# Rework of the second FFN projection's tail: weight-residual split shared between GpSimd and VectorE, expert-output rounding moved to VectorE, last combine done in fp32

A Trainium2 kernel in raw Bass, reviewed for correctness before it was run.

## The reference

~~~python
import numpy as np
import jax
import jax.numpy as jnp
def _softmax(x, axis=-1):
    return jax.nn.softmax(x, axis=axis)
def _gelu(x):
    return jax.nn.gelu(x, approximate=True)
def _silu(x):
    return jax.nn.silu(x)
def _sigmoid(x):
    return jax.nn.sigmoid(x)
def _layernorm(x, axis=-1, eps=1e-05):
    m = jnp.mean(x, axis=axis, keepdims=True)
    v = jnp.var(x, axis=axis, keepdims=True)
    return (x - m) / jnp.sqrt(v + eps)
def _scatter_add(tgt, idx, src, axis=0):
    return tgt.at[idx].add(src)
def _segment_sum(src, seg, n):
    return jax.ops.segment_sum(src, seg, n)
kernel_name = 'mk_adaln_ffn_d1_seqx_r4_637a3e'
def setup_inputs(seed: int=0):
    np.random.seed(seed)
    _w = jnp.asarray
    def _rec_inputs():
        import jax
        import jax.numpy as jnp
        _rk = jax.random.key(seed)
        x = -0.000125 + 0.9999 * jax.random.normal(jax.random.fold_in(_rk, 1), (32, 64, 256), jnp.float32)
        _lenS = 64 - jax.random.randint(jax.random.fold_in(_rk, 7), (32,), 0, max(1, 64 // 4) + 1, jnp.int32)
        _lenS2 = 64 - jax.random.randint(jax.random.fold_in(_rk, 8), (32,), 0, max(1, 64 // 4) + 1, jnp.int32)
        cond_1024 = jax.random.uniform(jax.random.fold_in(_rk, 11), (32, 256), jnp.float32, 0.0, 0.999927)
        return (x, cond_1024)
    x, cond_1024 = _rec_inputs()
    def _L0_cond_setup():
        import jax, jax.numpy as jnp
        import numpy as np
        DT = 0.001
        key = jax.random.key(seed)
        k1, k2 = jax.random.split(key)
        inputs = jax.random.normal(k1, (16, 512, 256), dtype=jnp.float32)
        initial_state = jax.random.uniform(k2, (16, 256), dtype=jnp.float32)
        return {'inputs': inputs, 'initial_state': initial_state}
    _L0_cond_all = _L0_cond_setup()
    _L0_cond_in = {k: v for k, v in _L0_cond_all.items() if k in ()}
    del _L0_cond_all
    def _L0_ffn_setup():
        import jax, jax.numpy as jnp
        import numpy as np
        HID, FFN, E, K = (256, 1024, 8, 2)
        CAP_FACTOR = 1.25
        key = jax.random.key(seed)
        k1, k2, k3, k4 = jax.random.split(key, 4)
        B, T = (4, 512)
        x = jax.random.normal(k1, (B, T, HID), dtype=jnp.float32)
        router_w = jax.random.normal(k2, (E, HID), dtype=jnp.float32) * 0.02
        w1 = jax.random.normal(k3, (E, HID, FFN), dtype=jnp.float32) * 0.02
        w2 = jax.random.normal(k4, (E, FFN, HID), dtype=jnp.float32) * 0.02
        return {'x': x, 'router_w': router_w, 'w1': w1, 'w2': w2}
    _L0_ffn_all = _L0_ffn_setup()
    _L0_ffn_in = {k: v for k, v in _L0_ffn_all.items() if k in ('router_w', 'w1', 'w2')}
    del _L0_ffn_all
    return {'x': x, 'cond_1024': cond_1024, 'L0_ffn_router_w': _L0_ffn_in['router_w'], 'L0_ffn_w1': _L0_ffn_in['w1'], 'L0_ffn_w2': _L0_ffn_in['w2']}
def reference(x, cond_1024, L0_ffn_router_w, L0_ffn_w1, L0_ffn_w2):
    import jax
    import jax.numpy as jnp
    def _L0_cond_ref(inputs, initial_state):
        import jax, jax.numpy as jnp
        import numpy as np
        DT = 0.001
        rates = jax.nn.relu(inputs) * DT
        c = initial_state[:, None, :] + jnp.cumsum(rates, axis=1)
        fl = jnp.floor(c)
        prev = jnp.concatenate([jnp.floor(initial_state)[:, None, :], fl[:, :-1, :]], axis=1)
        spikes = fl - prev
        return spikes / DT
    def _L0_ffn_ref(x, router_w, w1, w2):
        import jax, jax.numpy as jnp
        import numpy as np
        HID, FFN, E, K = (256, 1024, 8, 2)
        CAP_FACTOR = 1.25
        B, T, H = x.shape
        N = B * T
        x_flat = x.reshape(N, H)
        C = max(1, int(CAP_FACTOR * N / E * K))
        logits = x_flat @ router_w.T
        probs = jax.nn.softmax(logits, axis=-1)
        top_v, top_i = jax.lax.top_k(probs, K)
        top_v = top_v / jnp.sum(top_v, axis=-1, keepdims=True)
        out = jnp.zeros_like(x_flat)
        for k in range(K):
            eid = top_i[:, k]
            gate = top_v[:, k]
            onehot = jax.nn.one_hot(eid, E, dtype=jnp.int32)
            pos = jnp.take_along_axis(jnp.cumsum(onehot, axis=0), eid[:, None], axis=1)[:, 0] - 1
            keep = pos < C
            slot = jnp.where(keep, eid * C + pos, E * C)
            buf = jnp.zeros((E * C + 1, H), dtype=x.dtype).at[slot].add(x_flat * keep[:, None].astype(x.dtype))
            expert_in = buf[:E * C].reshape(E, C, H)
            h = jax.nn.gelu(jnp.einsum('ech,ehf->ecf', expert_in, w1), approximate=False)
            y = jnp.einsum('ecf,efh->ech', h, w2)
            tok = y.reshape(E * C, H)[jnp.minimum(slot, E * C - 1)]
            out = out + tok * (gate * keep.astype(x.dtype))[:, None]
        return out.reshape(B, T, H)
    x = x + _L0_ffn_ref(_L0_cond_ref(x, cond_1024), L0_ffn_router_w, L0_ffn_w1, L0_ffn_w2)
    return x
_drawn_inputs = setup_inputs
def setup_inputs(seed=0):
    import zlib
    import numpy as np
    out = dict(_drawn_inputs(seed))
    spreads = {}
    factors = {}
    for name, (base, spread) in spreads.items():
        noise = np.random.default_rng([zlib.crc32(name.encode()), seed]).standard_normal(out[name].shape)
        drawn = base * np.exp(spread * noise) if base else spread * noise
        out[name] = jnp.asarray(drawn.astype(out[name].dtype))
    for name, factor in factors.items():
        out[name] = (out[name] * factor).astype(out[name].dtype)
    return out
~~~

## The kernel before

This version passed the check below.

Parts that the change does not touch are left out, as marked.

~~~python
from contextlib import ExitStack
import concourse.bass as bass
import numpy as np
from concourse import mybir
F32 = mybir.dt.float32
F32R = mybir.dt.float32r
BF16 = mybir.dt.bfloat16
I32 = mybir.dt.int32
U32 = mybir.dt.uint32
ALU = mybir.AluOpType
ACT = mybir.ActivationFunctionType
AX_X = mybir.AxisListType.X
P = 128
DT = np.float32(0.001)
SPIKE = float(np.float32(1.0) / DT)
TOP_K = 2
CAP_FACTOR = 1.25
HALF_ULP = 2.0 ** -25
RUN_MAX = 0.49
FAR = 4096.0
def adaln_ffn_kernel(nc, x, cond, router_w, w1, w2, out):
    B, T, H = x.shape
    E, _, FFN = w1.shape
    N = B * T
    TILES = N // P
    BPT = P // T
    KC = H // P
    FC = FFN // P
    CAP = max(1, int(CAP_FACTOR * N / E * TOP_K))
    ST = 2
    SLOTS = ST * P
    PAIRS = P
    EVENTS = P
    JM = 8
    D = E // 2
    INFO = PAIRS + JM + 2
    X_MAX = RUN_MAX / (T * float(DT)) - 0.05
    PARTS = ((0, 10), (10, TILES))
    WARM_START = 8
    WARM = (3, 3, 1)
    POOL_TILES = 1
    XG = TILES // 2
    GW = 2 * H
# ... lines 44 to 47 left out
    with ExitStack() as ctx:
        def sb(name, shape, dt=F32):
            return ctx.enter_context(nc.sbuf_tensor(name, shape, dt))
        def psum(name, shape, dt=F32):
            return ctx.enter_context(nc.psum_tensor(name, shape, dt))
        def sem(name):
            return ctx.enter_context(nc.semaphore(name))
# ... lines 55 to 84 left out
        RING = 4
        rate = sb("rate", [P, RING, 2, H])
        theta_tok = sb("theta_tok", [P, TILES, H])
        XW = H + 4
# ... lines 89 to 126 left out
        PI = 4
# ... lines 128 to 140 left out
        WR = 4
# ... lines 142 to 159 left out
        NV = 1 + 1 + ST + 1 + 2 * ST * E
# ... lines 161 to 186 left out
        GQ = 4
        NQ = TILES // GQ
        V = 28
# ... lines 190 to 235 left out
        shift_set = sem("shift_set")
        exps = sem("exps")
        chose = sem("chose")
        ranked = sem("ranked")
        routes = sem("routes")
        placed = sem("placed")
        maps_set = sem("maps_set")
        info_set2 = sem("info_set2")
        mapped = sem("mapped")
        info_out = sem("info_out")
        map_out = sem("map_out")
        w2_hi_set = sem("w2_hi_set")
        w2_lo_set = sem("w2_lo_set")
        h_lo_set = sem("h_lo_set")
        y_hi_set = sem("y_hi_set")
        y_lo_set = sem("y_lo_set")
        combined = sem("combined")
        out_set = sem("out_set")
        y_ready = sem("y_ready")
        few_in = sem("few_in")
        indexed = sem("indexed")
        pair_mm = sem("pair_mm")
        paired = sem("paired")
        w1_in = [sem(f"w1_in{i}") for i in range(D)]
        h_ready = sem("h_ready")
        h_done = sem("h_done")
        y_set = sem("y_set")
        added = sem("added")
        summed_up = sem("summed_up")
# ... lines 265 to 285 left out
        CUM = [bank[i] for i in range(3)]
        DIF = [bank[3 + i] for i in range(3)]
        TH = [bank[6 + i] for i in range(2)]
# ... lines 289 to 298 left out
        MAP = [bank[i][:, 0:INFO] for i in (0, 1, 6, 7)]
        OUT = [bank[t][:, 0:H] for t in range(ST)]
        HID = [[bank[2], bank[3]], [bank[4], bank[5]]]
        Y = [bank[6][:, 0:H], bank[7][:, 0:H]]
        CH = FC // 2
        warmed = sem("warmed")
        warm_set = sem("warm_set")
        csum = bank[0][:, 0:KC * P].rearrange("p (k n) -> p k n", k=KC)
        logit = bank[1][:, 0:E]
        rank_ps = bank[2][:, 0:TOP_K * E]
        total_ps = bank[3][:, 0:TOP_K * E]
        block = ctx.enter_context(nc.Block())
        @block.sync
        def _(sp):
            sp.dma_start(cond3[:, :], cond.unsqueeze(0).to_broadcast([3, B, H])).then_inc(small_in, 16)
            for g in range(XG):
                sp.dma_start(x_sb[:, 2 * g:2 * g + 2, :], x_tiles[:, 2 * g:2 * g + 2, :]).then_inc(x_in[g], 16)
            for e in range(E):
                if e >= WR:
                    sp.wait_ge(w2_lo_set, e - WR + 1)
                sp.dma_start(w2_sb[:, e % WR, :, :], w2[e].rearrange("(f p) c -> p f c", p=P)).then_inc(w2_in[e], 16)
                if e == 1:
                    for g in range(XG):
                        sp.wait_ge(x_in[g], 16)
                    sp.dma_start(out_tiles, x_sb[:, :, :]).then_inc(copied, 16)
            sp.wait_ge(copied, 16)
            sp.wait_ge(added, 16 * ST)
            sp.wait_ge(verdict_set, 1)
            with sp.If(sp.value_load(verdict[0:1, 0:1]) != P * NV):
                with sp.Fori(0, TILES) as j:
                    sp.wait_ge(g_rates, j + 1)
                    sp.dma_start(g_x[:, :], x_tiles[:, bass.ds(j, 1), :].rearrange("p a c -> p (a c)")).then_inc(gx_in, 16)
                with sp.Fori(0, E // 2) as pair:
                    for side in range(2):
                        e = pair * 2 + side
                        sp.wait_ge(y_mm, pair * (2 * NQ) + 1)
                        sp.dma_start(g_w1[:, side, :, :], w1[bass.ds(e, 1), :, :].rearrange("e (k p) f -> p (e k) f", p=P)).then_inc(w_in[side], 16)
                        sp.dma_start(g_w2[:, side, :, :], w2[bass.ds(e, 1), :, :].rearrange("e (k p) c -> p (e k) c", p=P)).then_inc(w_in[side], 16)
                sp.wait_ge(y_add, E * NQ * GQ + 1)
                sp.dma_start(out_tiles, g_acc[:, :, :]).then_inc(out_done, 16)
                sp.wait_ge(out_done, 16)
        @block.gpsimd
        def _(pool):
# ... lines 342 to 347 left out
            g.memset(ident[:, :], 0.0).then_inc(consts, 1)
            pool.wait_ge(consts, 5)
            for i in range(3):
                g.affine_select(out=ident3[i * B:(i + 1) * B, :], in_=ident3[i * B:(i + 1) * B, :],
                                compare_op=ALU.not_equal, fill=1.0, base=0, pattern=[[-1, B]],
                                channel_multiplier=1).then_inc(masks, 1)
            pool.wait_ge(masks, 3)
            for m in (cum_seq, cum_tile):
                g.affine_select(out=m[:, :], in_=m[:, :], compare_op=ALU.is_ge, fill=0.0, base=0,
                                pattern=[[1, P]], channel_multiplier=-1).then_inc(consts, 1)
            g.affine_select(out=step_seq[:, :], in_=step_seq[:, :], compare_op=ALU.not_equal, fill=1.0, base=0,
                            pattern=[[-1, P]], channel_multiplier=1).then_inc(consts, 1)
            pool.wait_ge(consts, 8)
            g.memset(cum_seq[0:T, T:P], 0.0).then_inc(masks, 1)
            g.affine_select(out=step_seq[:, :], in_=step_seq[:, :], compare_op=ALU.not_equal, fill=-1.0, base=1,
                            pattern=[[-1, P]], channel_multiplier=1).then_inc(consts, 1)
            pool.wait_ge(consts, 9)
            g.memset(step_seq[0:T, T:P], 0.0).then_inc(masks, 1)
            g.affine_select(out=ident[:, :], in_=ident[:, :], compare_op=ALU.not_equal, fill=1.0, base=0,
                            pattern=[[-1, P]], channel_multiplier=1).then_inc(masks, 1)
            def numbers(out, pattern, base=0, step=0):
                return g.iota(out, pattern, base=base, channel_multiplier=step,
                              allow_small_or_imprecise_dtypes=True)
            g.memset(zeros_b[:, :], 0.0).then_inc(masks, 1)
            numbers(slot1[:, :], [[1, SLOTS]], 1).then_inc(slot1_set, 1)
# ... lines 373 to 384 left out
            for e in range(E):
                g.memset(slot_map[:, :, e, INFO - 1:INFO], float(e % 2 * H) - FAR).then_inc(masks, 1)
            pool.wait_ge(consts, 10)
            g.memset(first_two[:, 0:1], 1.0).then_inc(masks, 1)
            g.memset(first_two[:, E + 1:E + 2], 1.0).then_inc(masks, 1)
            pool.wait_ge(slot1_set, 1)
            for k in range(KC):
                g.affine_select(out=key_diag[:, k, :], in_=slot1[:, k * P:(k + 1) * P], compare_op=ALU.is_equal,
                                fill=0.0, base=0, pattern=[[-1, P]], channel_multiplier=1).then_inc(masks, 1)
            for d in range(D):
                g.memset(w1_got[:, d, :], 0.0).then_inc(cleared, 1)
            pool.wait_ge(cleared, D)
            pool.wait_ge(slots_set, 2)
            for j in range(TILES - POOL_TILES, TILES):
                g.tensor_scalar(to_slot[:, j, :], slot1[:, :], slot_of[:, j:j + 1], None, ALU.is_equal).then_inc(slotted2, 1)
            def split_w2(e):
                pool.wait_ge(w2_hi_set, e + 1)
                g.tensor_tensor(w2_lo[:, e % 2, :, :], w2_sb[:, e % WR, :, :], w2_hi[:, e % 3, :, :],
                                ALU.subtract).then_inc(w2_lo_set, 1)
            def map_pairs(e):
                for t in range(ST):
                    ins = g.tensor_scalar(slot_map[:, t, e, 0:PAIRS], slot1[:, 0:PAIRS], pair_at[:, t, e:e + 1],
                                          None, ALU.is_equal)
                ins.then_inc(pairs_mapped, 1)
            def gather(d):
                pool.wait_ge(indexed, d + 1)
                g.indirect_dma_start(
                    out=w1_got[:, d, :], out_offset=None, in_=w1_rows[:, :],
                    in_offset=bass.IndirectOffsetOnAxis(ap=w1_index[:, d:d + 1], axis=0),
                    bounds_check=E * H - 1, oob_is_err=False, compute_op=ALU.bypass).then_inc(w1_in[d], 16)
            split_w2(0)
            pool.wait_ge(pair_at_set, 1)
            for e in range(1, 4):
                map_pairs(e)
            gather(0)
            map_pairs(4)
            map_pairs(5)
            gather(1)
            map_pairs(6)
            map_pairs(7)
            gather(2)
            gather(3)
            pool.wait_ge(copied, 16)
            for t in range(ST):
                pool.wait_ge(out_set, t + 1)
                g.indirect_dma_start(
                    out=out_rows[:, :], out_offset=bass.IndirectOffsetOnAxis(ap=out_index[:, t:t + 1], axis=0),
                    in_=ffn_out[:, t, :], in_offset=None, bounds_check=N - 1, oob_is_err=False,
                    compute_op=ALU.add).then_inc(added, 16)
            pool.wait_ge(added, 16 * ST)
        MASKS = 30
        @block.tensor
        def _(pe):
            def keep_warm(n):
                for _ in range(n):
                    nc.tensor.matmul(bank[2][:, 0:4 * P], ones_b[:, :],
                                     ones_b[:, :].unsqueeze(1).to_broadcast([P, 4, P]), start=True, stop=True)
            def spread_theta(g):
                if g >= 2:
                    pe.wait_ge(theta_out, g - 1)
                for i in range(2):
                    j = 2 * g + i
                    mm = nc.tensor.matmul(TH[g % 2][:, i * H:(i + 1) * H],
                                          spread[:, BPT * j:BPT * (j + 1), :].rearrange("k b t -> k (b t)"),
                                          theta3[:, :], start=True, stop=True)
                mm.then_inc(thetas, 1)
            def cumulate(g):
# ... lines 452 to 454 left out
                nc.tensor.matmul(CUM[g % 3][:, 0:GW], cum_seq[:, :],
                                 rate[:, g % RING, :, :].rearrange("p j c -> p (j c)"),
                                 start=True, stop=True).then_inc(cums, 1)
            def difference(g):
                pe.wait_ge(floored, g + 1)
# ... lines 460 to 463 left out
                nc.tensor.matmul(DIF[g % 3][:, 0:GW], step_seq[:, :],
                                 floors[:, g % RING, :, :].rearrange("p j c -> p (j c)"),
                                 start=True, stop=True).then_inc(diffs, 1)
            def count_active(part):
                lo, hi = PARTS[part]
                pe.wait_ge(act_set, part + 1)
                pe.wait_ge(masks, MASKS)
                if part == 0:
                    pe.wait_ge(theta_out, XG)
                nc.tensor.matmul(within_ps[:, lo:hi], cum_tile[:, :], active[:, lo:hi], start=True, stop=True)
                nc.tensor.matmul(total_ps_s[:, lo:hi], ones_b[:, :], active[:, lo:hi], start=True, stop=True).then_inc(prefixed, 1)
            pe.wait_ge(ones_set, 1)
            keep_warm(WARM_START)
# ... lines 477 to 522 left out
            for t in range(ST):
                for k in range(KC):
                    mm = nc.tensor.matmul(keyed_ps[t][:, k * P:(k + 1) * P], spikesT[:, k, t * P:(t + 1) * P],
                                          key_diag[:, k, :], start=True, stop=True)
            mm.then_inc(keyed_mm, 1)
            def count_slots(dst, src):
                for t in range(ST):
                    mm = nc.tensor.matmul(dst[:, t, :], cum_tile[:, :], src[:, t, :], start=True, stop=(t == 0))
                    for before_t in range(t):
                        mm = nc.tensor.matmul(dst[:, t, :], ones_b[:, :], src[:, before_t, :],
                                              start=False, stop=(before_t == t - 1))
                return mm
            pe.wait_ge(chose, TOP_K)
            count_slots(rank_ps_s, chosen).then_inc(ranked, 1)
            nc.tensor.matmul(place_ps[:, 0, :], ones_b[:, :], zeros_b[:, :], start=True, stop=False)
            pe.wait_ge(routes, 1)
            for t in range(ST):
                if t:
                    nc.tensor.matmul(place_ps[:, t, :], ones_b[:, :], routed[:, 0, :], start=True, stop=False)
                for u in range(ST):
                    nc.tensor.matmul(place_ps[:, t, 1::2], ones_b[:, :], routed[:, u, 0::2],
                                     start=False, stop=False, skip_group_check=True)
                mm = nc.tensor.matmul(place_ps[:, t, :], cum_tile[:, :], routed[:, t, :], start=False, stop=True)
            mm.then_inc(placed, 1)
            def make_map(d):
# ... lines 548 to 565 left out
            def hidden(d):
                pe.wait_ge(w1_in[d], 16)
                pe.wait_ge(map_out, d + 1)
                for half in range(2):
                    if d >= 2:
                        pe.wait_ge(h_done, 4 * (d - 2) + 2 * half + 2)
                    for i in range(CH):
                        f = half * CH + i
                        mm = nc.tensor.matmul(HID[d % 2][half][:, i * PAIRS:(i + 1) * PAIRS],
                                              w1_got[:, d, f * P:(f + 1) * P], ev_pair[:, d, :], start=True, stop=True)
                    mm.then_inc(h_ready, 1)
            def project(e):
                d = e // 2
                if e >= 2:
                    pe.wait_ge(y_set, e - 1)
                else:
                    pe.wait_ge(map_out, 3 + e)
                pe.wait_ge(w2_hi_set, e + 1)
                for f in range(FC):
                    if f % CH == 0:
                        pe.wait_ge(h_done, 4 * d + 2 * (f // CH) + 1)
                    nc.tensor.matmul(Y[e % 2], hT_hi[:, d % 2, f, :], w2_hi[:, e % 3, f, :],
                                     start=(f == 0), stop=False)
                pe.wait_ge(w2_lo_set, e + 1)
                for f in range(FC):
                    nc.tensor.matmul(Y[e % 2], hT_hi[:, d % 2, f, :], w2_lo[:, e % 2, f, :],
                                     start=False, stop=False)
                for f in range(FC):
                    if f % CH == 0:
                        pe.wait_ge(h_lo_set, 2 * d + f // CH + 1)
                    mm = nc.tensor.matmul(Y[e % 2], hT_lo[:, d % 2, f, :], w2_hi[:, e % 3, f, :],
                                          start=False, stop=(f == FC - 1))
                mm.then_inc(y_ready, 1)
            def combine(d):
                pe.wait_ge(paired, d + 1)
                pe.wait_ge(y_hi_set, d + 1)
                for t in range(ST):
                    nc.tensor.matmul(OUT[t], to_out[:, d, t * P:(t + 1) * P], y_hi[:, d % 2, :],
                                     start=(d == 0), stop=False)
                pe.wait_ge(y_lo_set, d + 1)
                for t in range(ST):
                    nc.tensor.matmul(OUT[t], to_out[:, d, t * P:(t + 1) * P], y_lo[:, d % 2, :],
                                     start=False, stop=(d == D - 1)).then_inc(combined, 1)
            for d in range(D - 1):
                make_map(d)
                keep_warm(WARM[d])
            hidden(0)
            project(0)
            make_map(D - 1)
            take_pairs()
            for d in range(D):
                if d + 1 < D:
                    hidden(d + 1)
                project(2 * d + 1)
                if d + 1 < D:
                    project(2 * d + 2)
                combine(d)
            pe.wait_ge(summed_up, 1)
            nc.tensor.matmul(verdict_ps, fine_sum[:, :], carry_f[:, :], start=True, stop=True).then_inc(verdict_mm, 1)
            pe.wait_ge(added, 16 * ST)
            pe.wait_ge(verdict_set, 1)
            with pe.If(pe.value_load(verdict[0:1, 0:1]) != P * NV):
# ... lines 628 to 632 left out
                with pe.Fori(0, TILES) as j:
                    pe.wait_ge(g_rates, j + 2)
                    for k in range(KC):
                        mm = nc.tensor.matmul(csum[:, k, :], g_rate[:, k * P:(k + 1) * P], cum_seq[:, :], start=True, stop=True)
                    mm.then_inc(g_cums, 1)
                    pe.wait_ge(g_xts, j + 1)
# ... lines 639 to 641 left out
                    pe.wait_ge(g_hot, j + 1)
                    nc.tensor.matmul(rank_ps, cum_tile[:, :], g_oh[:, :], start=True, stop=True)
                    nc.tensor.matmul(total_ps, ones_b[:, :], g_oh[:, :], start=True, stop=True).then_inc(g_ranks, 1)
                pe.wait_ge(g_routed, 1)
                with pe.Fori(0, E // 2) as pair:
# ... lines 647 to 668 left out
        def _(act):
            act.dma_start(router_rows[:, :], router_w).then_inc(few_in, 16)
            def take_theta(g):
                act.wait_ge(thetas, g + 1)
                nc.scalar.copy(theta_tok[:, 2 * g:2 * g + 2, :].rearrange("p j c -> p (j c)"), TH[g % 2][:, 0:GW]).then_inc(theta_out, 1)
            def take_spikes(g):
                act.wait_ge(diffs, g + 1)
                for i in range(2):
                    j = 2 * g + i
# ... lines 678 to 683 left out
            for g in range(XG - 3, XG):
                take_spikes(g)
            act.wait_ge(warm_set, 1)
            nc.scalar.activation(warm[:, 1:2], warm[:, 0:1], ACT.Exp).then_inc(warmed, 1)
            def round_w2(e):
                act.wait_ge(w2_in[e], 16)
                if e >= 3:
                    act.wait_ge(y_ready, e - 2)
                nc.scalar.copy(w2_hi[:, e % 3, :, :], w2_sb[:, e % WR, :, :]).then_inc(w2_hi_set, 1)
            def take_map(d):
                act.wait_ge(info_out, d + 1)
                nc.scalar.copy(ev_pair[:, d, :], MAP[d][:, 0:PAIRS]).then_inc(map_out, 1)
            def gelu(d):
                if d >= 2:
                    act.wait_ge(y_ready, 2 * (d - 1))
                for half in range(2):
                    act.wait_ge(h_ready, 2 * d + half + 1)
                    for dst in (hT_hi, hT):
                        nc.scalar.activation(dst[:, d % 2, half * CH:(half + 1) * CH, :].rearrange("p f n -> p (f n)"),
                                             HID[d % 2][half][:, 0:CH * PAIRS], ACT.Gelu, scale=SPIKE).then_inc(h_done, 1)
            def round_y(d):
                act.wait_ge(y_set, 2 * d + 2)
                if d >= 2:
                    act.wait_ge(combined, ST * (d - 1))
                nc.scalar.copy(y_hi[:, d % 2, :], y[:, d % 2, :]).then_inc(y_hi_set, 1)
            round_w2(0)
            round_w2(1)
            act.wait_ge(compactT, 1)
            nc.scalar.copy(spikesT[:, 0, :], slotsT_ps[0]).then_inc(spikesT_out, 1)
            act.wait_ge(shift_set, 1)
            nc.scalar.activation(expo[:, :, :], shifted[:, :, :], ACT.Exp).then_inc(exps, 1)
            act.wait_ge(warmed, 1)
            nc.scalar.activation(warm[:, 2:3], warm[:, 0:1], ACT.Gelu).then_inc(warmed, 1)
            round_w2(2)
            act.wait_ge(informed, 1)
            act.wait_ge(masks, MASKS)
            nc.scalar.activation(to_slot[:, :, :].rearrange("p j s -> p (j s)"), x_sb[:, :, :].rearrange("p j c -> p (j c)"),
                                 ACT.Relu, bias=x_bound[:, 0:1], accum_out=faults[:, 0:1]).then_inc(x_seen, 1)
            for d in range(D - 1):
                take_map(d)
            gelu(0)
            round_w2(3)
            take_map(D - 1)
            gelu(1)
            round_w2(4)
            round_y(0)
            round_w2(5)
            gelu(2)
            round_w2(6)
            round_y(1)
            round_w2(7)
            gelu(3)
            round_y(2)
            round_y(3)
            for t in range(ST):
                act.wait_ge(combined, ST * (D - 1) + t + 1)
                nc.scalar.copy(ffn_out[:, t, :], OUT[t]).then_inc(out_set, 1)
            act.wait_ge(added, 16 * ST)
            act.wait_ge(verdict_set, 1)
            with act.If(act.value_load(verdict[0:1, 0:1]) != P * NV):
                act.sem_inc(h_act, 1)
                with act.Fori(0, TILES) as j:
                    act.wait_ge(g_max, j + 1)
                    nc.scalar.activation(g_e[:, :], logit, ACT.Exp, bias=g_one[:, 1:2]).then_inc(g_exps, 1)
                with act.Fori(0, E * NQ) as step:
                    for f in range(FC):
                        act.wait_ge(h_mm, step * FC + f + 1)
                        if f == 0:
                            act.wait_ge(y_mm, step + 1)
                        nc.scalar.activation(g_h[:, f, :], bank[f % 2][:, 0:GQ * P], ACT.Gelu).then_inc(h_act, 1)
        @block.vector
        def _(dve):
# ... lines 756 to 771 left out
            link(v.tensor_copy(theta_hi[:, :], theta[:, :]))
            link(v.tensor_tensor(theta_r[:, :], theta[:, :], theta_hi[:, :], ALU.subtract))
            link(v.tensor_copy(theta_mid[:, :], theta_r[:, :]))
            loose(v.tensor_copy(theta3[0:B, :], theta_hi[0:B, :]))
            loose(v.tensor_copy(theta3[B:2 * B, :], theta_mid[B:2 * B, :]))
            v.tensor_tensor(theta3[2 * B:, :], theta_r[2 * B:, :], theta_mid[2 * B:, :], ALU.subtract).then_inc(theta_set, 1)
            def take_rates(g):
                dve.wait_ge(x_in[g], 16)
# ... lines 780 to 802 left out
            for g in range(XG):
# ... lines 804 to 821 left out
                if g == 4:
                    v.tensor_tensor(router3[:, 2, :, :], router_r[:, :, :], router3[:, 1, :, :], ALU.subtract).then_inc(router3_set, 1)
                if g == XG - 2:
                    mark_active(0)
# ... lines 826 to 843 left out
            v.tensor_tensor(shifted[:, :, :], logit_s, top_l[:, :].unsqueeze(2).to_broadcast([P, ST, E]),
                            ALU.subtract).then_inc(shift_set, 1)
            for t in range(ST):
                loose(v.tensor_scalar(base[:, t, :], first_two[:, :], inactive[:, t:t + 1], unused[:, t:t + 1], ALU.mult, ALU.add))
# ... lines 848 to 873 left out
            v.tensor_tensor(pair_at[:, :, :], place_ps[:, :, 0:E], routed[:, :, 0:E], ALU.mult).then_inc(pair_at_set, 1)
            loose(v.tensor_tensor(ev_start[:, :, :], place_ps[:, :, E:2 * E], routed[:, :, E:2 * E], ALU.subtract))
            loose(v.tensor_copy(places[:, :, :], place_ps))
            dve.wait_ge(vec, steps[0])
# ... lines 878 to 884 left out
                ins.then_inc(maps_set, 1)
            def make_indices(d):
                one = lambda tile: tile[:, d:d + 1]
                dve.wait_ge(mapped, d + 1)
                link(v.tensor_scalar(one(nth), MAP[d][:, PAIRS + JM:PAIRS + JM + 1], -1.0, part[:, 0:1], ALU.mult, ALU.add))
                loose(v.tensor_scalar(one(ev_base), MAP[d][:, INFO - 1:INFO], 2 * d * H - 1 + FAR, None, ALU.add))
                v.scalar_tensor_tensor(nth_chan[:, d, :], eight[:, :], one(nth), MAP[d][:, PAIRS:PAIRS + JM],
                                       ALU.is_equal, ALU.mult, accum_out=one(ev_chan)).then_inc(info_out, 1)
                dve.wait_ge(info_out, d + 1)
                dve.wait_ge(vec, steps[0])
                v.tensor_scalar(one(w1_index), one(ev_chan), one(ev_base), 0.0, ALU.add, ALU.max).then_inc(indexed, 1)
            def split_w2(e):
                if e == 1:
                    dve.wait_ge(w2_lo_set, 1)
                dve.wait_ge(w2_hi_set, e + 1)
                if e >= 2:
                    dve.wait_ge(y_ready, e - 1)
                v.tensor_tensor(w2_lo[:, e % 2, :, :], w2_sb[:, e % WR, :, :], w2_hi[:, e % 3, :, :],
                                ALU.subtract).then_inc(w2_lo_set, 1)
            def split_h(d):
                for half in range(2):
                    dve.wait_ge(h_done, 4 * d + 2 * half + 2)
                    at = (slice(None), d % 2, slice(half * CH, (half + 1) * CH), slice(None))
                    v.tensor_tensor(hT_lo[at], hT[at], hT_hi[at], ALU.subtract).then_inc(h_lo_set, 1)
            def take_y(e):
                d = e // 2
                dve.wait_ge(y_ready, e + 1)
                if e % 2 == 0:
                    v.tensor_scalar(y_even[:, d % 2, :], Y[0], pair_gate[:, e:e + 1], None, ALU.mult).then_inc(y_set, 1)
                else:
                    dve.wait_ge(y_set, e)
                    v.scalar_tensor_tensor(y[:, d % 2, :], Y[1], pair_gate[:, e:e + 1], y_even[:, d % 2, :],
                                           ALU.mult, ALU.add).then_inc(y_set, 1)
            def split_y(d):
                dve.wait_ge(y_hi_set, d + 1)
                if d >= 2:
                    dve.wait_ge(combined, ST * (d - 1))
                v.tensor_tensor(y_lo[:, d % 2, :], y[:, d % 2, :], y_hi[:, d % 2, :], ALU.subtract).then_inc(y_lo_set, 1)
            make_maps(0)
            make_maps(1)
            loose(v.tensor_tensor(top_sum[:, :], best[:, :, 0], best[:, :, 1], ALU.add))
            make_maps(2)
            make_indices(0)
            loose(v.reciprocal(top_inv[:, :], top_sum[:, :]))
            make_maps(3)
            make_maps(4)
            dve.wait_ge(vec, steps[0])
            loose(v.tensor_tensor(gate1[:, :], best[:, :, 0], top_inv[:, :], ALU.mult))
            loose(v.tensor_tensor(gate2[:, :], best[:, :, 1], top_inv[:, :], ALU.mult))
            make_indices(1)
# ... lines 935 to 943 left out
            link(v.tensor_copy(pair_info[:, :, 0, :], gates[:, :, :]))
            link(v.tensor_tensor(gates_r[:, :, :], gates[:, :, :], pair_info[:, :, 0, :], ALU.subtract))
            link(v.tensor_copy(pair_info[:, :, 1, :], gates_r[:, :, :]))
            loose(v.tensor_scalar(pair_info[:, :, 3, :], slot_no[:, :].unsqueeze(2).to_broadcast([P, ST, E]), 1.0, None, ALU.add))
            v.tensor_tensor(pair_info[:, :, 2, :], gates_r[:, :, :], pair_info[:, :, 1, :], ALU.subtract).then_inc(info_set2, 1)
            split_h(0)
            split_w2(1)
            make_indices(3)
            dve.wait_ge(pair_mm, 1)
            link(v.tensor_copy(pairs[:, :, :], pair_ps))
            loose(v.tensor_tensor(pair_slot[:, :], pairs[:, 0::2, 3], pairs[:, 1::2, 3], ALU.add))
            link(v.tensor_tensor(pair_a[:, :], pairs[:, :, 0], pairs[:, :, 1], ALU.add))
            link(v.tensor_tensor(pair_gate[:, :], pair_a[:, :], pairs[:, :, 2], ALU.add))
            take_y(0)
            for d in range(D):
                v.tensor_scalar(to_out[:, d, :], slot1[:, :], pair_slot[:, d:d + 1], None, ALU.is_equal).then_inc(paired, 1)
            split_w2(2)
            split_h(1)
            take_y(1)
            split_w2(3)
            split_y(0)
            take_y(2)
            split_w2(4)
            split_h(2)
            C = 1
            link(v.tensor_scalar(in_range[:, :], cond3[:, :], 0.0, None, ALU.is_ge))
            link(v.scalar_tensor_tensor(theta_r[:, :], cond3[:, :], 1.0, in_range[:, :], ALU.is_lt, ALU.mult))
            link(v.tensor_reduce(theta[:, 0:1], theta_r[:, :], AX_X, ALU.add))
            loose(v.tensor_scalar(faults[0:3 * B, C:C + 1], theta[:, 0:1], -1.0, float(H), ALU.mult, ALU.add))
            C += 1
            loose(v.tensor_scalar(faults[:, C:C + 1], before[:, TILES:TILES + 1], -float(SLOTS), None, ALU.add))
            C += 1
            take_y(3)
            split_w2(5)
            split_y(1)
            take_y(4)
            split_w2(6)
            split_h(3)
            take_y(5)
            split_w2(7)
            split_y(2)
            link(v.tensor_scalar(chan_hit[:, :, :], chan[:, :, :], 0.0, None, ALU.is_gt))
            link(v.tensor_reduce(hits[:, :], chan_hit[:, :, :], AX_X, ALU.add))
            loose(v.tensor_tensor(faults[:, C:C + ST], hits[:, :], slot_info[:, :, 2], ALU.not_equal))
            C += ST
            for ends, room in ((0, PAIRS), (E, EVENTS)):
                loose(v.tensor_scalar(faults[:, C:C + ST * E].rearrange("p (t e) -> p t e", t=ST),
                                      places[:, :, ends:ends + E], -float(room), None, ALU.add))
                C += ST * E
            assert C == NV
            dve.wait_ge(x_seen, 1)
            dve.wait_ge(vec, steps[0])
            take_y(6)
            link(v.tensor_scalar(fine[:, :], faults[:, :], 0.0, None, ALU.is_le))
            v.tensor_reduce(fine_sum[:, :], fine[:, :], AX_X, ALU.add).then_inc(summed_up, 1)
            take_y(7)
            split_y(3)
            dve.wait_ge(verdict_mm, 1)
            link(v.tensor_copy(fine_all[:, :], verdict_ps))
            v.tensor_copy(verdict[:, :], fine_all[:, :]).then_inc(verdict_set, 1)
            dve.wait_ge(added, 16 * ST)
            dve.wait_ge(verdict_set, 1)
            with dve.If(dve.value_load(verdict[0:1, 0:1]) != P * NV):
                dve.sem_inc(g_rates, 1)
                dve.sem_inc(y_add, 1)
                dve.wait_ge(turned, 1)
                setup = [0]
                def set_up(ins):
                    setup[0] += 1
# ... lines 1013 to 1017 left out
                set_up(v.tensor_tensor(gs_gt[:, :, :], gs_f[:, :, :], stateT[:, :, :], ALU.is_gt))
                set_up(v.tensor_tensor(floor_stateT[:, :, :], gs_f[:, :, :], gs_gt[:, :, :], ALU.subtract))
                set_up(v.memset(g_seen[:, :], 0.0))
                with dve.Fori(0, TILES) as j:
# ... lines 1022 to 1036 left out
                    link(v.tensor_tensor(g_gt[:, :, :], g_cf[:, :, :], g_c[:, :, :], ALU.is_gt))
                    link(v.tensor_tensor(g_fl[:, :, :], g_cf[:, :, :], g_gt[:, :, :], ALU.subtract))
                    fl = g_fl[:, :, :].rearrange("p k (b t) -> p (k b) t", b=BPT)
                    spk = g_sp[:, :, :].rearrange("p k (b t) -> p (k b) t", b=BPT)
                    link(v.tensor_tensor(spk[:, :, 1:T], fl[:, :, 1:T], fl[:, :, 0:T - 1], ALU.subtract))
                    for k in range(KC):
                        link(v.tensor_tensor(spk[:, k * BPT:(k + 1) * BPT, 0], fl[:, k * BPT:(k + 1) * BPT, 0],
                                                     floor_stateT[:, k, bass.ds(j * BPT, BPT)], ALU.subtract))
                    v.tensor_scalar(g_xt[:, :, :], g_sp[:, :, :], SPIKE, None, ALU.mult).then_inc(g_xts, 1)
                    dve.wait_ge(g_xts, j + 1)
# ... lines 1047 to 1084 left out
_INS = ["x", "cond_1024", "L0_ffn_router_w", "L0_ffn_w1", "L0_ffn_w2"]
_OUTS = [((32, 64, 256), "float32")]
def kernel(**inputs):
# ... lines 1088 to 1093 left out
    for name in _INS:
        a = _np.ascontiguousarray(inputs[name])
        arrays[f"in_{name}_dram"] = a
        args.append(nc.dram_tensor(f"in_{name}_dram", a.shape, _mybir.dt.from_np(a.dtype), kind="ExternalInput").ap())
    for i, (shape, dtype) in enumerate(_OUTS):
        dt = _mybir.dt.from_np(_np.dtype(dtype))
        args.append(nc.dram_tensor(f"out_{i}_dram", shape, dt, kind="ExternalOutput").ap())
# ... lines 1101 to 1104 left out
~~~

## The change

The change shortens the pipeline from the second projection to the output. The odd experts' `w2_lo` residuals from expert 3 onward move from VectorE to GpSimd, with one semaphore per expert because two engines now produce them out of step. The rounded output `y_hi` is computed on VectorE straight from `Y[1]` and `y_even`, so ScalarE no longer takes part. The last `combine` multiplies the full-precision `y` by the one-hot `to_out` viewed as fp32, so the final pair needs no hi/lo split.

~~~diff
--- before.py
+++ after.py
@@ -244,9 +244,9 @@
         mapped = sem("mapped")
         info_out = sem("info_out")
         map_out = sem("map_out")
         w2_hi_set = sem("w2_hi_set")
-        w2_lo_set = sem("w2_lo_set")
+        w2_lo_set = [sem(f"w2_lo_set{e}") for e in range(E)]
         h_lo_set = sem("h_lo_set")
         y_hi_set = sem("y_hi_set")
         y_lo_set = sem("y_lo_set")
         combined = sem("combined")
@@ -314,9 +314,9 @@
             for g in range(XG):
                 sp.dma_start(x_sb[:, 2 * g:2 * g + 2, :], x_tiles[:, 2 * g:2 * g + 2, :]).then_inc(x_in[g], 16)
             for e in range(E):
                 if e >= WR:
-                    sp.wait_ge(w2_lo_set, e - WR + 1)
+                    sp.wait_ge(w2_lo_set[e - WR], 1)
                 sp.dma_start(w2_sb[:, e % WR, :, :], w2[e].rearrange("(f p) c -> p f c", p=P)).then_inc(w2_in[e], 16)
                 if e == 1:
                     for g in range(XG):
                         sp.wait_ge(x_in[g], 16)
@@ -398,10 +398,12 @@
             for j in range(TILES - POOL_TILES, TILES):
                 g.tensor_scalar(to_slot[:, j, :], slot1[:, :], slot_of[:, j:j + 1], None, ALU.is_equal).then_inc(slotted2, 1)
             def split_w2(e):
                 pool.wait_ge(w2_hi_set, e + 1)
+                if e >= 2:
+                    pool.wait_ge(y_ready, e - 1)
                 g.tensor_tensor(w2_lo[:, e % 2, :, :], w2_sb[:, e % WR, :, :], w2_hi[:, e % 3, :, :],
-                                ALU.subtract).then_inc(w2_lo_set, 1)
+                                ALU.subtract).then_inc(w2_lo_set[e], 1)
             def map_pairs(e):
                 for t in range(ST):
                     ins = g.tensor_scalar(slot_map[:, t, e, 0:PAIRS], slot1[:, 0:PAIRS], pair_at[:, t, e:e + 1],
                                           None, ALU.is_equal)
@@ -423,8 +425,11 @@
             map_pairs(6)
             map_pairs(7)
             gather(2)
             gather(3)
+            split_w2(3)
+            split_w2(5)
+            split_w2(7)
             pool.wait_ge(copied, 16)
             for t in range(ST):
                 pool.wait_ge(out_set, t + 1)
                 g.indirect_dma_start(
@@ -577,17 +582,19 @@
             def project(e):
                 d = e // 2
                 if e >= 2:
                     pe.wait_ge(y_set, e - 1)
+                    if e % 2:
+                        pe.wait_ge(y_hi_set, d)
                 else:
                     pe.wait_ge(map_out, 3 + e)
                 pe.wait_ge(w2_hi_set, e + 1)
                 for f in range(FC):
                     if f % CH == 0:
                         pe.wait_ge(h_done, 4 * d + 2 * (f // CH) + 1)
                     nc.tensor.matmul(Y[e % 2], hT_hi[:, d % 2, f, :], w2_hi[:, e % 3, f, :],
                                      start=(f == 0), stop=False)
-                pe.wait_ge(w2_lo_set, e + 1)
+                pe.wait_ge(w2_lo_set[e], 1)
                 for f in range(FC):
                     nc.tensor.matmul(Y[e % 2], hT_hi[:, d % 2, f, :], w2_lo[:, e % 2, f, :],
                                      start=False, stop=False)
                 for f in range(FC):
@@ -597,16 +604,22 @@
                                           start=False, stop=(f == FC - 1))
                 mm.then_inc(y_ready, 1)
             def combine(d):
                 pe.wait_ge(paired, d + 1)
+                if d == D - 1:
+                    pe.wait_ge(y_set, 2 * d + 2)
+                    for t in range(ST):
+                        nc.tensor.matmul(OUT[t], to_out[:, d, t * P:(t + 1) * P].bitcast(F32), y[:, d % 2, :],
+                                         start=False, stop=True).then_inc(combined, 1)
+                    return
                 pe.wait_ge(y_hi_set, d + 1)
                 for t in range(ST):
                     nc.tensor.matmul(OUT[t], to_out[:, d, t * P:(t + 1) * P], y_hi[:, d % 2, :],
                                      start=(d == 0), stop=False)
                 pe.wait_ge(y_lo_set, d + 1)
                 for t in range(ST):
                     nc.tensor.matmul(OUT[t], to_out[:, d, t * P:(t + 1) * P], y_lo[:, d % 2, :],
-                                     start=False, stop=(d == D - 1)).then_inc(combined, 1)
+                                     start=False, stop=False).then_inc(combined, 1)
             for d in range(D - 1):
                 make_map(d)
                 keep_warm(WARM[d])
             hidden(0)
@@ -700,13 +713,8 @@
                     act.wait_ge(h_ready, 2 * d + half + 1)
                     for dst in (hT_hi, hT):
                         nc.scalar.activation(dst[:, d % 2, half * CH:(half + 1) * CH, :].rearrange("p f n -> p (f n)"),
                                              HID[d % 2][half][:, 0:CH * PAIRS], ACT.Gelu, scale=SPIKE).then_inc(h_done, 1)
-            def round_y(d):
-                act.wait_ge(y_set, 2 * d + 2)
-                if d >= 2:
-                    act.wait_ge(combined, ST * (d - 1))
-                nc.scalar.copy(y_hi[:, d % 2, :], y[:, d % 2, :]).then_inc(y_hi_set, 1)
             round_w2(0)
             round_w2(1)
             act.wait_ge(compactT, 1)
             nc.scalar.copy(spikesT[:, 0, :], slotsT_ps[0]).then_inc(spikesT_out, 1)
@@ -725,17 +733,13 @@
             round_w2(3)
             take_map(D - 1)
             gelu(1)
             round_w2(4)
-            round_y(0)
             round_w2(5)
             gelu(2)
             round_w2(6)
-            round_y(1)
             round_w2(7)
             gelu(3)
-            round_y(2)
-            round_y(3)
             for t in range(ST):
                 act.wait_ge(combined, ST * (D - 1) + t + 1)
                 nc.scalar.copy(ffn_out[:, t, :], OUT[t]).then_inc(out_set, 1)
             act.wait_ge(added, 16 * ST)
@@ -893,15 +897,13 @@
                 dve.wait_ge(info_out, d + 1)
                 dve.wait_ge(vec, steps[0])
                 v.tensor_scalar(one(w1_index), one(ev_chan), one(ev_base), 0.0, ALU.add, ALU.max).then_inc(indexed, 1)
             def split_w2(e):
-                if e == 1:
-                    dve.wait_ge(w2_lo_set, 1)
                 dve.wait_ge(w2_hi_set, e + 1)
                 if e >= 2:
                     dve.wait_ge(y_ready, e - 1)
                 v.tensor_tensor(w2_lo[:, e % 2, :, :], w2_sb[:, e % WR, :, :], w2_hi[:, e % 3, :, :],
-                                ALU.subtract).then_inc(w2_lo_set, 1)
+                                ALU.subtract).then_inc(w2_lo_set[e], 1)
             def split_h(d):
                 for half in range(2):
                     dve.wait_ge(h_done, 4 * d + 2 * half + 2)
                     at = (slice(None), d % 2, slice(half * CH, (half + 1) * CH), slice(None))
@@ -915,11 +917,14 @@
                     dve.wait_ge(y_set, e)
                     v.scalar_tensor_tensor(y[:, d % 2, :], Y[1], pair_gate[:, e:e + 1], y_even[:, d % 2, :],
                                            ALU.mult, ALU.add).then_inc(y_set, 1)
             def split_y(d):
-                dve.wait_ge(y_hi_set, d + 1)
                 if d >= 2:
                     dve.wait_ge(combined, ST * (d - 1))
+                v.scalar_tensor_tensor(y_hi[:, d % 2, :], Y[1], pair_gate[:, 2 * d + 1:2 * d + 2], y_even[:, d % 2, :],
+                                       ALU.mult, ALU.add).then_inc(y_hi_set, 1)
+                dve.wait_ge(y_hi_set, d + 1)
+                dve.wait_ge(y_set, 2 * d + 2)
                 v.tensor_tensor(y_lo[:, d % 2, :], y[:, d % 2, :], y_hi[:, d % 2, :], ALU.subtract).then_inc(y_lo_set, 1)
             make_maps(0)
             make_maps(1)
             loose(v.tensor_tensor(top_sum[:, :], best[:, :, 0], best[:, :, 1], ALU.add))
@@ -959,9 +964,8 @@
                 v.tensor_scalar(to_out[:, d, :], slot1[:, :], pair_slot[:, d:d + 1], None, ALU.is_equal).then_inc(paired, 1)
             split_w2(2)
             split_h(1)
             take_y(1)
-            split_w2(3)
             split_y(0)
             take_y(2)
             split_w2(4)
             split_h(2)
@@ -973,15 +977,13 @@
             C += 1
             loose(v.tensor_scalar(faults[:, C:C + 1], before[:, TILES:TILES + 1], -float(SLOTS), None, ALU.add))
             C += 1
             take_y(3)
-            split_w2(5)
             split_y(1)
             take_y(4)
             split_w2(6)
             split_h(3)
             take_y(5)
-            split_w2(7)
             split_y(2)
             link(v.tensor_scalar(chan_hit[:, :, :], chan[:, :, :], 0.0, None, ALU.is_gt))
             link(v.tensor_reduce(hits[:, :], chan_hit[:, :, :], AX_X, ALU.add))
             loose(v.tensor_tensor(faults[:, C:C + ST], hits[:, :], slot_info[:, :, 2], ALU.not_equal))
@@ -996,9 +998,8 @@
             take_y(6)
             link(v.tensor_scalar(fine[:, :], faults[:, :], 0.0, None, ALU.is_le))
             v.tensor_reduce(fine_sum[:, :], fine[:, :], AX_X, ALU.add).then_inc(summed_up, 1)
             take_y(7)
-            split_y(3)
             dve.wait_ge(verdict_mm, 1)
             link(v.tensor_copy(fine_all[:, :], verdict_ps))
             v.tensor_copy(verdict[:, :], fine_all[:, :]).then_inc(verdict_set, 1)
             dve.wait_ge(added, 16 * ST)
~~~

## The check

The check is the build for the chip, then a run in the instruction-level simulator with its race detector on. The run must end, and the outputs must be finite and agree with the reference within bounds. The ways it can end:

A. it passes
B. a data race: two accesses to the same memory (SBUF, PSUM or DRAM) that nothing orders, a PSUM bank conflict among them
C. a semaphore race: a wait that different increments can meet, or an increment or clear that is not ordered with a wait and can change what the wait sees
D. deadlock or hang: instructions wait on each other for ever, whether the build finds the cycle, the simulator stops, or the run times out
E. NaN or inf turns up in an output or on the way
F. wrong values: finite, but they differ from the reference by more than the check allows
G. a read of memory that was never written or still holds another tile's data, or an access out of bounds
H. the build refuses the kernel: no space, an operand or instruction that the hardware rules do not allow, or a check of the builder such as low-precision accumulation
I. the chip stops the program with an error

## The review, before the run

**PSUM bank of `Y[1]` (bank 7), the riskiest place.** `split_y(d)` now reads `Y[1]` a second time, after `take_y(2d+1)`. The old guard `pe.wait_ge(y_set, e - 1)` would let PE overwrite the bank after `take_y` alone. The new `if e % 2: pe.wait_ge(y_hi_set, d)` closes this. Projects 3, 5 and 7 wait for `y_hi_set` 1, 2 and 3, which `split_y(0)`, `(1)` and `(2)` supply. Pair 3 has no `split_y` and no later writer of `Y[1]` on the fast path.

**`y_even`.** `split_y(0)` reads slot 0, and `take_y(4)` rewrites it only after `y_ready` ≥ 5. Project 4 follows project 3 on PE, and project 3 waited for `y_hi_set` ≥ 1. Slot 1 is covered the same way through project 5. The read after write is covered by `dve.wait_ge(y_set, e)` in the preceding odd `take_y`.

**`y_hi`, `y_lo`, `y`.**
- `split_y(2)` waits `combined` ≥ 2, so combine 0 has finished with slot 0.
- `y_lo` is computed after own-engine waits on `y_hi_set` ≥ d+1 and `y_set` ≥ 2d+2. At those points `y_set` reaches 2, 4 and 6, so each wait can be met.
- `take_y(5)` and `take_y(7)` rewrite `y` after combines 0 and 1, which waited on `y_lo_set`.

**Last combine.** `y_set` ≥ 8 is exactly eight `take_y` calls. `combined` counts 2 per pair, so it reaches 6 before combine 3, then 7 and 8. ScalarE waits for 7 and 8. The group opens at d = 0 with `start`, and now closes with the fp32 matmul's `stop=True`. The verdict matmul still follows a wait that covers `take_y(7)`.

**`w2_lo`.** Each `w2_lo_set[e]` has one increment: GpSimd for 0, 3, 5, 7 and VectorE for 1, 2, 4, 6. All eight are covered once. Slot 1 is rewritten for e = 3, 5, 7 after `y_ready` ≥ 2, 4, 6, so projects 1, 3 and 5 are done. Slot 0 follows the same rule on VectorE. The dropped `dve.wait_ge(w2_lo_set, 1)` only ordered increments of the shared counter.

**`w2_hi` and `w2_sb`.** `round_w2(e)` waits for project e−3, which waited on `w2_lo_set[e-3]`, so the GpSimd reader is finished too. SP reloads a ring slot after `w2_lo_set[e - WR]`. That split had waited on `w2_hi_set`, so ScalarE's read is also over.

**Deadlock.**
- GpSimd reaches `split_w2(3)` after `gather(3)`, which needs `make_indices(3)`. VectorE does that before any `take_y`.
- Project 3 needs `split_y(0)` and GpSimd's split 3, which need `y_ready` ≥ 2.
- Project 4 needs gelu 2, behind `round_w2(5)`, which needs `y_ready` ≥ 3 and a load released by `w2_lo_set[1]`.
- Gelu 3 sits behind `round_w2(7)`, needing `w2_lo_set[3]` and `y_ready` ≥ 5. Both precede project 6.
- `split_w2(5)` and `(7)` need projects 3 and 5, both earlier on PE. GpSimd's scatters come later.
- No cycle appears.

**Numerics.** `y_hi` rounds the same expression as `y`, and `y_lo` takes the remainder. The fp32 product with a one-hot matrix loses nothing.

**Build.** Seven more semaphores should fit the 256 on the core that the Trainium skill's overview page gives, of which some are reserved. VectorE already writes the sibling `y_lo`, and the new op has the operand form of `take_y`: one PSUM and one SBUF tensor. The doubtful line is `to_out[...].bitcast(F32)`, since the declaration is not shown. A 4-byte `to_out` keeps 128 columns. A bf16 one would leave 64 and the build would refuse it. `F32R` is among the defined dtypes, and a view of `to_out` to fp32 keeps 128 columns only from a 4-byte type, so fp32r is the likely declaration. This line deserves the least trust.

Chances: A 82%, B 5%, C 2%, D 2%, E 1%, F 2%, G 1%, H 4%, I 1%.

Forecast: A

## The result

The version passed the check.

## Which parts matter

Each of these was run through the same check:

- the change without its part at lines 601 to 708 (from `pe.wait_ge(y_hi_set, d + 1)`) of the kernel before: deadlocked ("DeadlockException: Deadlock detected! / simulate(): machine quiescent with 21 timeline(s) still parked — deadlock: /   core 0 I-1232: parked on SemWait { wait: SyncWait { sync_type: semaphore, id: 174, ant_name: Some("combined"), wait_mode: sem_ge_imm, wait_value: Some(7), wait_reg: None }, receive_overhead_ns: 8 }")

## Why

The passing run and the run with one part left out together show that the last combine and the removed producers of `y_hi` belong together.

**Last combine and `y_hi_set`.** The version removes every `round_y` call on ScalarE and the call `split_y(3)` on VectorE. The remaining increments of `y_hi_set` come from `split_y(0)`, `split_y(1)` and `split_y(2)`, so the counter ends at 3. In the full version `combine(3)` takes the early branch, waits `pe.wait_ge(y_set, 2 * d + 2)`, which is 8, and returns. Eight `take_y` calls supply those 8.

The run without the part at lines 601 to 708 shows the slip. It is read here as restoring the old path for the last pair.
- In PE's order, `combine(3)` comes last in its loop over `d`, after `project(7)`, and waits for `y_hi_set` ≥ 4.
- No later instruction on VectorE or ScalarE raises that counter to 4.
- PE's combines 0, 1 and 2 come earlier and have raised `combined` to 2 × 3 = 6.
- In ScalarE's order, the output copies follow `gelu(3)`, and the first waits for 2 × 3 + 0 + 1 = 7. That is the printed wait on `combined` with value 7.

ScalarE therefore waits for PE, and PE waits for an increment that nothing issues. VectorE and GpSimd are held further down the chain, through `verdict_mm` and `out_set`. The message prints only the `combined` wait, so the rest is read from the code.

**`Y[1]` read twice.** `split_y(d)` reads `Y[1]` again in an instruction issued after `take_y(2d+1)`, which raises `y_set`. The old wait `pe.wait_ge(y_set, e - 1)` covers only the first read. `pe.wait_ge(y_hi_set, d)` covers the second: projects 3, 5 and 7 wait for 1, 2 and 3. In PE's order the second read is also covered without it: `combine(d - 1)` comes before `project(2 * d + 1)` and has already waited for `y_hi_set` ≥ d, so the new wait states an order that PE already keeps (not run without it). Had the wait asked for `d + 1`, project 3 would wait for a second increment, which `split_y(1)` issues only after `take_y(3)`, and `take_y(3)` needs project 3 (not run).

**`w2_lo` made by two engines.** Each `w2_lo_set[e]` gets exactly one increment: GpSimd for 0, 3, 5, 7 and VectorE for 1, 2, 4, 6. On a shared counter GpSimd's split 3 could count before VectorE's split 2, because it waits for `y_ready` ≥ 2 and not for that split. Project 2's wait for 3 could then pass before its residual exists (not run). The new `pool.wait_ge(y_ready, e - 1)` keeps slot 1 from being rewritten before projects 1, 3 and 5 have finished with it.

**`y` as a matmul operand.** The last pair uses `y` slot 1. `take_y(7)` can overwrite it only after project 7, which PE issues after combine 2, and combine 1 has by then waited on `y_lo_set` ≥ 2. Nothing rewrites the slot on the fast path after `combine(3)` reads it.

**Numerics and build.** `y_hi` repeats the operands and operation of `y`, and `y_lo` holds the remainder. The fp32 view of `to_out` holds zeros and ones. The pass shows that the view is accepted and that the result stays in bounds.

The runs do not settle whether the other parts are each needed, and the dtypes of `to_out` and `y_hi` are not known, since their declarations are left out.

## On a chip

The pass does not show that GpSimd's splits really overlap VectorE's work: the Trainium skill's page "SBUF — State Buffer" says a VectorE instruction with two SBUF inputs and a GpSimd instruction that reads SBUF exclude each other for a whole instruction. That bears on time, not on the result. Nothing shown reports a run on a chip.

## The review in hindsight

The review forecast a pass, and that was right. The deciding step was counting both counters to their final values: "`y_hi_set` 1, 2 and 3, which `split_y(0)`, `(1)` and `(2)` supply", then "`y_set` ≥ 8 is exactly eight `take_y` calls" and `combined` at 6 before combine 3, then 7 and 8. The printed deadlock of the reduced version stops at that step from 6 to 7.

Two gaps remain. The review said that the old guard on `Y[1]` would let PE overwrite the bank after `take_y` alone, but `combine(d - 1)`, earlier in PE's order, already waits for the same count of `y_hi_set`. The review noted that pair 3 has no `split_y`, but did not say that the early `return` in `combine` is therefore required, because the old path would wait for `y_hi_set` ≥ 4 against a total of 3. That link is the one the extra run exposed.

It gave the least trust to `to_out[...].bitcast(F32)`. With the declaration left out this was a fair reservation, and its inference of a 4-byte type is consistent with the pass.

## What to carry to other kernels

When a change removes the calls that feed a semaphore, add up the increments that remain and compare the total with the largest wait on every engine. Here 3 increments against a wait for 4 stopped the run, and the message printed a wait on a different semaphore further down the chain. So, from a printed wait, go back to the engine that should have met it and ask what that engine is waiting for.
